# Unsplit fp32 products for part of the turned adjacency blocks, with layer-norm scaling moved to the scalar engine

A Trainium2 kernel in raw Bass, reviewed for correctness before it was run.

## The reference

~~~python
import numpy as np
import jax
import jax.numpy as jnp
def _softmax(x, axis=-1):
    return jax.nn.softmax(x, axis=axis)
def _gelu(x):
    return jax.nn.gelu(x, approximate=True)
def _silu(x):
    return jax.nn.silu(x)
def _sigmoid(x):
    return jax.nn.sigmoid(x)
def _layernorm(x, axis=-1, eps=1e-05):
    m = jnp.mean(x, axis=axis, keepdims=True)
    v = jnp.var(x, axis=axis, keepdims=True)
    return (x - m) / jnp.sqrt(v + eps)
def _scatter_add(tgt, idx, src, axis=0):
    return tgt.at[idx].add(src)
def _segment_sum(src, seg, n):
    return jax.ops.segment_sum(src, seg, n)
kernel_name = 'mk_adj_resnorm_d2_adj_r2_18570c'
def setup_inputs(seed: int=0):
    np.random.seed(seed)
    _w = jnp.asarray
    def _rec_inputs():
        import jax
        import jax.numpy as jnp
        _gk = jax.random.key(seed)
        x = -0.0005207 + 1.001 * jax.random.normal(jax.random.fold_in(_gk, 1), (4096, 128), jnp.float32)
        _a = jax.random.bernoulli(jax.random.fold_in(_gk, 2), 0.00390625, (4096, 4096))
        _a = jnp.logical_or(_a, jnp.swapaxes(_a, -1, -2))
        _a = jnp.logical_or(_a, jnp.eye(4096, dtype=bool))
        _af = _a.astype(jnp.float32)
        _af = _af * jax.random.uniform(jax.random.fold_in(_gk, 3), (4096, 4096), jnp.float32, 0.05, 5.41998)
        adj = _af
        return (x, adj)
    x, adj = _rec_inputs()
    def _L0_gnn_setup():
        import jax, jax.numpy as jnp
        import numpy as np
        N = 4096
        C = 128
        key = jax.random.key(seed)
        k1, k2, k3 = jax.random.split(key, 3)
        x = jax.random.normal(k1, (N, C), dtype=jnp.float32)
        evals = jax.random.uniform(k2, (N,), dtype=jnp.float32)
        evecs = jax.random.normal(k3, (N, N), dtype=jnp.float32)
        t = jnp.ones((1,), dtype=jnp.float32)
        return {'x': x, 'evals': evals, 'evecs': evecs, 't': t}
    _L0_gnn_all = _L0_gnn_setup()
    _L0_gnn_in = {k: v for k, v in _L0_gnn_all.items() if k in ('evals', 't')}
    del _L0_gnn_all
    def _L1_gnn_setup():
        import jax, jax.numpy as jnp
        import numpy as np
        key = jax.random.key(seed)
        k1, k2, k3, k4 = jax.random.split(key, 4)
        N, H = (4096, 128)
        inputs = jax.random.normal(k1, (N, H), dtype=jnp.float32)
        adj = jax.random.uniform(k2, (N, N), dtype=jnp.float32)
        W = jax.random.normal(k3, (H, H), dtype=jnp.float32)
        b = jax.random.normal(k4, (H,), dtype=jnpp.float32) if False else jax.random.normal(k4, (H,), dtype=jnp.float32)
        return {'inputs': inputs, 'adj': adj, 'W': W, 'b': b}
    _L1_gnn_all = _L1_gnn_setup()
    _L1_gnn_in = {k: v for k, v in _L1_gnn_all.items() if k in ('W', 'b')}
    del _L1_gnn_all
    return {'x': x, 'adj': adj, 'L0_gnn_evals': _L0_gnn_in['evals'], 'L0_gnn_t': _L0_gnn_in['t'], 'L1_gnn_W': _L1_gnn_in['W'], 'L1_gnn_b': _L1_gnn_in['b']}
def reference(x, adj, L0_gnn_evals, L0_gnn_t, L1_gnn_W, L1_gnn_b):
    import jax
    import jax.numpy as jnp
    def _L0_gnn_ref(x, evals, evecs, t):
        import jax, jax.numpy as jnp
        import numpy as np
        N = 4096
        C = 128
        t_eff = jnp.clip(t[0], 1e-08, None)
        x_spec = jnp.einsum('nk,nc->kc', evecs, x)
        coefs = jnp.exp(-evals * t_eff)[:, None]
        out = jnp.einsum('nk,kc->nc', evecs, coefs * x_spec)
        return out
    def _L1_gnn_ref(inputs, adj, W, b):
        import jax, jax.numpy as jnp
        import numpy as np
        N = adj.shape[0]
        adj_hat = adj + jnp.eye(N, dtype=adj.dtype)
        deg = jnp.sum(adj_hat, axis=1, keepdims=True)
        adj_norm = adj_hat / deg
        pre_sup = inputs @ W
        out = adj_norm @ pre_sup + b
        return jnp.tanh(out)
    x = _layernorm(x + _L0_gnn_ref(x, L0_gnn_evals, adj, L0_gnn_t), axis=-1)
    x = _layernorm(x + _L1_gnn_ref(x, adj, L1_gnn_W, L1_gnn_b), axis=-1)
    return x
_drawn_inputs = setup_inputs
def setup_inputs(seed=0):
    import zlib
    import numpy as np
    out = dict(_drawn_inputs(seed))
    spreads = {}
    factors = {}
    for name, (base, spread) in spreads.items():
        noise = np.random.default_rng([zlib.crc32(name.encode()), seed]).standard_normal(out[name].shape)
        drawn = base * np.exp(spread * noise) if base else spread * noise
        out[name] = jnp.asarray(drawn.astype(out[name].dtype))
    for name, factor in factors.items():
        out[name] = (out[name] * factor).astype(out[name].dtype)
    return out
~~~

## The kernel before

This version passed the check below.

~~~python
import concourse.bass as bass
from concourse import mybir
from contextlib import ExitStack
from dataclasses import dataclass
@dataclass(frozen=True)
class Load:
    group: int
    wide: int
    buf: int
@dataclass(frozen=True)
class Step:
    load: int
    last_of_load: bool
    group: int
    unit: int
    half: int
    spectral: bool
    graph: bool
    row: int
def spectral_then_graph_conv(nc, x, adj, evals, t, W, b, out):
    f32 = mybir.dt.float32
    f32r = mybir.dt.float32r
    ALU = mybir.AluOpType
    ACT = mybir.ActivationFunctionType
    P = 128
    N, C = x.shape
    assert C == P and N % (4 * P) == 0
    R = 4
    CW = 512
    NG = N // (R * P)
    NK = N // CW
    JB = CW // P
    NU = NG // 2
    PAIRS = 2 * NK
    LAST = NG - 1
    RING1 = 4
    RING = 6
    LAG = 3
    AHEAD = 2
    BUFS = 3
    EPS = 1e-5
    QP = 32
    QN = P // QP
    RB = CW // QP
    WQ = 2 * CW // QN
    assert NG == NK == 8 and JB == R == QN
    def wides2(g):
        newest = (g - 1) // 2 if g else NU - 1
        known = [u for u in range(NU) if 2 * u + 1 < g and u != newest]
        unknown = [u for u in range(NU) if 2 * u + 1 >= g and u != newest]
        order = []
        while known or unknown:
            if unknown:
                order.append(unknown.pop(0))
            if known:
                order.append(known.pop(0))
        return order + [newest]
    ROWS3 = [0, 7, 1, 6, 2, 5, 3, 4]
    LOADS = []
    WORK = []
    for g in range(NG):
        for u in wides2(g):
            LOADS.append(Load(g, u, u if g == 0 else (len(LOADS) - NU) % BUFS))
            units = (2 * u + 1, 2 * u) if 2 * u + 1 == g else (2 * u, 2 * u + 1)
            WORK.append([(f, True, f < g, -1) for f in units])
    for row, g in enumerate(ROWS3):
        for u in range(g // 2, NU):
            LOADS.append(Load(g, u, (len(LOADS) - NU) % BUFS))
            WORK.append([(f, False, True, row) for f in (2 * u, 2 * u + 1) if f >= g])
    NL = len(LOADS)
    STEP = [Step(n, w == WORK[n][-1] and half == 1, LOADS[n].group, w[0], half, w[1], w[2], w[3])
            for n in range(NL) for w in WORK[n] for half in range(2)]
    STEPS = len(STEP)
    BEFORE = [next((m for m in range(n - 1, -1, -1) if LOADS[m].buf == LOADS[n].buf), None) for n in range(NL)]
    LAST_STEP = [max(s for s in range(STEPS) if STEP[s].load == n) for n in range(NL)]
    def on_vector(s):
        if STEP[s].spectral:
            return s % 16 in (2, 5, 8, 11, 14) if STEP[s].group < 3 else s % 4 == 2
        return s % 7 in (2, 5)
    DVE_LO = [s for s in range(STEPS) if on_vector(s)]
    POOL_LO = [s for s in range(STEPS) if not on_vector(s)]
    LO_BY_DVE = {s: i + 1 for i, s in enumerate(DVE_LO)}
    LO_BY_POOL = {s: i + 1 for i, s in enumerate(POOL_LO)}
    LATE_POOL = [q for q in range(PAIRS) if q % 4 == 1]
    LATE_DVE = [q for q in range(PAIRS) if q % 4 != 1]
    END2 = [max(s for s in range(STEPS) if STEP[s].spectral and STEP[s].group == g) for g in range(NG)]
    END3 = [max(s for s in range(STEPS) if STEP[s].row == r) for r in range(NG)]
    FIRST = {}
    FIRST_GRAPH = {}
    for s in range(STEPS):
        FIRST.setdefault((STEP[s].group, STEP[s].row), s)
        if STEP[s].spectral and STEP[s].graph:
            FIRST_GRAPH.setdefault(STEP[s].group, s)
    POSITIONS = STEPS + LAG + 12
    def since2(p, g):
        return p - (END2[g] + LAG + 1)
    def since3(p, row):
        return p - (END3[row] + LAG + 1)
    def landed(n):
        return 16 * QN * sum(1 for m in range(n + 1) if LOADS[m].buf == LOADS[n].buf)
    def slot(s):
        return (s + RING1) % RING
    adj_x = adj.rearrange("(g p r) (k w) -> g k p r w", r=R, p=P, w=CW)
    x_n = x.rearrange("(g p r) c -> g p (r c)", p=P, r=R)
    adj_q = adj.rearrange("(v a e n) (u q w) -> v e u q n a w", v=NU, e=2, n=QP, q=QN, w=WQ)
    x_v = x.rearrange("(u a e h r) c -> u e a h (r c)", u=NU, e=2, h=QP // R, r=R)
    out_v = out.rearrange("(u a e h r) c -> u e a h (r c)", u=NU, e=2, h=QP // R, r=R)
    scratch = out[0:N // P].rearrange("a c -> (a c)")
    deg_by_tile = scratch.rearrange("(g p r) -> p g r", p=P, r=R)
    deg_by_group = scratch.rearrange("(u a e h r) -> u e a h r", u=NU, e=2, h=QP // R, r=R)
    def spread(a, m):
        return a.rearrange("p (i m) -> p m i", m=JB)[:, m]
    ctx = ExitStack()
    with ctx:
        def sb(name, shape, dt=f32):
            return ctx.enter_context(nc.sbuf_tensor(name, shape, dt))
        def sem(name):
            return ctx.enter_context(nc.semaphore(name))
        raw = sb("raw", [P, NK, R, CW])
        hi = sb("hi", [P, RING, 2 * CW], f32r)
        with nc.sbuf_tensor("vt", [P, RING, 2 * CW], f32) as vt:
            pass
        lo = sb("lo", [P, RING, 2 * CW], f32r)
        x_sb = sb("x_sb", [P, NG, R * C])
        s_hi = sb("s_hi", [P, N // P * C], f32r)
        with nc.sbuf_tensor("ev_t", [NU, 2 * CW], f32) as ev_t, nc.sbuf_tensor("ev_v", [NU, 2 * CW], f32) as ev_v:
            pass
        s_lo = sb("s_lo", [P, N // P * C], f32r)
        with nc.sbuf_tensor("xg_hi", [P, 2, R * C], f32r) as xg_hi, \
                nc.sbuf_tensor("xg_lo", [P, 2, R * C], f32r) as xg_lo, \
                nc.sbuf_tensor("spec", [P, 2, 2 * CW], f32) as spec, nc.sbuf_tensor("xn", [P, 2, R * C], f32) as xn:
            pass
        p_hi = sb("p_hi", [P, N // P * C], f32r)
        p_lo = sb("p_lo", [P, N // P * C], f32r)
        stage = sb("stage", [P, 2, CW])
        ident = sb("ident", [P, P])
        w_sb = sb("w_sb", [P, C])
        b_bc = sb("b_bc", [P, C])
        t_bc = sb("t_bc", [P, 1])
        neg_t = sb("neg_t", [P, 1])
        coef = sb("coef", [P, NK, JB])
        rsum = sb("rsum", [P, NG, R * NK])
        rows = sb("rows", [P, NG, R])
        deg = sb("deg", [P, NG, R])
        rdeg_tile = sb("rdeg_tile", [P, NG, R])
        rdeg = sb("rdeg", [P, NG, R])
        stats = sb("stats", [P, 2, R, 6])
        mv = sb("mv", [P, 2, R, 2])
        eps_sb = sb("eps_sb", [P, R])
        mhalf = sb("mhalf", [P, R])
        veps = sb("veps", [P, 2, R])
        rstd = sb("rstd", [P, 2, R])
        ps = ctx.enter_context(nc.psum_tensor("ps", [P, 8, CW], f32))
        def save(g):
            return raw[:, 2 * BUFS + g // R, g % R, :]
        def load_buffer(n):
            return raw[:, 2 * LOADS[n].buf:2 * LOADS[n].buf + 2].rearrange("p k r w -> p (k r w)")
        def acc2(g):
            return ps[:, g % 2, :]
        def acc3(g):
            return ps[:, 2 + g % 2, :]
        def acc_row(row):
            return ps[:, 4 + row % 4, :]
        raw_in = [sem(f"raw_in{k}") for k in range(NK)]
        block_in = [sem(f"block_in{u}") for u in range(NU)]
        xn_in = [sem("xn_in_even"), sem("xn_in_odd")]
        x_in = [sem("x_in_even"), sem("x_in_odd")]
        w_in, b_in, ev_in, t_in, deg_out, deg_in = map(sem, ("w_in", "b_in", "ev_in", "t_in", "deg_out", "deg_in"))
        stored = sem("stored")
        ident0, ident_ready, mhalf_ready, eps_ready = map(sem, ("ident0", "ident_ready", "mhalf_ready", "eps_ready"))
        negt_ready, ev_turned, evT_done, coef_ready = map(sem, ("negt_ready", "ev_turned", "evT_done", "coef_ready"))
        xhi_ready, x_ready = sem("xhi_ready"), sem("x_ready")
        hi1_ready, lo1_ready, pool_lo1_ready, mm1_done = map(sem, ("hi1_ready", "lo1_ready", "pool_lo1_ready", "mm1_done"))
        spec_out, sT_done, shi_ready, s_ready = map(sem, ("spec_out", "sT_done", "shi_ready", "s_ready"))
        vturned, hi_ready, lo_ready, pool_lo_ready, mm_done = map(
            sem, ("vturned", "hi_ready", "lo_ready", "pool_lo_ready", "mm_done"))
        acc_out, accT_done, h_ready, st2, mv2, ve2, rs2, x1_ready = map(
            sem, ("acc_out", "accT_done", "h_ready", "st2", "mv2", "ve2", "rs2", "x1_ready"))
        x1T_done, x1T_ready, xw_done, phi_ready, p_ready, saved = map(
            sem, ("x1T_done", "x1T_ready", "xw_done", "phi_ready", "p_ready", "saved"))
        deg_s, sum3, sumT_done, pre3, tanh_ready, y_ready, st3, mv3, ve3, rs3, out_ready = map(
            sem, ("deg_s", "sum3", "sumT_done", "pre3", "tanh_ready", "y_ready", "st3", "mv3", "ve3", "rs3", "out_ready"))
        def wait_lo1(eng, q):
            if q in LATE_POOL:
                eng.wait_ge(pool_lo1_ready, LATE_POOL.index(q) + 1)
            else:
                eng.wait_ge(lo1_ready, PAIRS * LAST + LATE_DVE.index(q) + 1)
        def wait_lo(eng, s):
            if on_vector(s):
                eng.wait_ge(lo_ready, LO_BY_DVE[s])
            else:
                eng.wait_ge(pool_lo_ready, LO_BY_POOL[s])
        def wait_slot(eng, s):
            if s >= RING:
                eng.wait_ge(mm_done, s - RING + 1)
            elif slot(s) < RING1:
                eng.wait_ge(mm1_done, PAIRS * LAST + PAIRS - RING1 + slot(s) + 1)
        def wait_buffer(eng, n):
            if BEFORE[n] is None:
                halves = range(4 * LOADS[n].buf, 4 * LOADS[n].buf + 4)
                wait_lo1(eng, max(q for q in halves if q in LATE_POOL))
                wait_lo1(eng, max(q for q in halves if q in LATE_DVE))
            else:
                eng.wait_ge(vturned, LAST_STEP[BEFORE[n]] + 1)
        def load_quarters(eng, n, quarters):
            ld = LOADS[n]
            for q in quarters:
                eng.dma_start(load_buffer(n)[q * QP:(q + 1) * QP].rearrange("p (a w) -> p a w", w=WQ),
                              adj_q[ld.group // 2, ld.group % 2, ld.wide, q]).then_inc(block_in[ld.buf], 16)
        blk = ctx.enter_context(nc.Block())
        @blk.sync
        def _(sp):
            def load1(src, k, freed=None, count=None):
                if freed is not None:
                    sp.compute_val(src.offset * 4)
                    sp.wait_ge(freed, count)
                sp.dma_start(raw[:, k], src).then_inc(raw_in[k], 16)
            def load_xn(v, par):
                sp.dma_start(xn[:, par, :], x_n[v]).then_inc(xn_in[par], 16)
            def visit1(v, par, v_index):
                for k in range(NK):
                    load1(adj_x[v_index, k], k, lo1_ready, (v - 1) * PAIRS + (2 * k + 2))
                    if k == 3 and par is not None:
                        sp.wait_ge(x_ready, v)
                        load_xn(v_index + 1, par)
            load_xn(0, 0)
            for k in range(NK):
                load1(adj_x[0, k], k)
                if k == 3:
                    load_xn(1, 1)
            with sp.Fori(0, NU - 1) as d:
                visit1(2 * d + 1, 0, 2 * d + 1)
                visit1(2 * d + 2, 1, 2 * d + 2)
            visit1(LAST, None, LAST)
            for n in range(NL):
                wait_buffer(sp, n)
                load_quarters(sp, n, (0, 1))
                g = n // NU
                if n % NU == NU - 1 and g < NG:
                    sp.dma_start(x_sb[:, g, :], x_v[g // 2, g % 2]).then_inc(x_in[g % 2], 16)
                if n == 2 * NU - 1:
                    sp.wait_ge(deg_s, 3)
                    sp.dma_start(deg_by_tile, rdeg_tile[:, :, :]).then_inc(deg_out, 16)
                if n == 3 * NU - 1:
                    sp.wait_ge(deg_out, 16)
                    for h in range(NG):
                        sp.dma_start(rdeg[:, h, :], deg_by_group[h // 2, h % 2]).then_inc(deg_in, 16)
        @blk.gpsimd
        def _(pool):
            nc.gpsimd.memset(ident[:, :], 0.0).then_inc(ident0, 1)
            pool.wait_ge(ident0, 1)
            nc.gpsimd.affine_select(out=ident[:, :], in_=ident[:, :], compare_op=ALU.not_equal, fill=1.0,
                                    base=0, pattern=[[-1, P]], channel_multiplier=1).then_inc(ident_ready, 1)
            nc.gpsimd.memset(mhalf[:, :], -0.5).then_inc(mhalf_ready, 1)
            nc.gpsimd.memset(eps_sb[:, :], EPS).then_inc(eps_ready, 1)
            pool.wait_ge(mhalf_ready, 1)
            pool.wait_ge(eps_ready, 1)
            for q in LATE_POOL:
                k, h = q // 2, q % 2
                pool.wait_ge(hi1_ready, PAIRS * LAST + (q + 1))
                nc.gpsimd.tensor_tensor(lo[:, q % RING1, :],
                                        raw[:, k, 2 * h:2 * h + 2, :].rearrange("p r n -> p (r n)"),
                                        hi[:, q % RING1, :].bitcast(f32), ALU.subtract).then_inc(pool_lo1_ready, 1)
            def inverse_deviation(par, n, mv_sem, ve_sem, rs_sem):
                pool.wait_ge(mv_sem, n + 1)
                nc.gpsimd.tensor_tensor(veps[:, par, :], mv[:, par, :, 1], eps_sb[:, :], ALU.add).then_inc(ve_sem, 1)
                pool.wait_ge(ve_sem, n + 1)
                nc.gpsimd.tensor_tensor(rstd[:, par, :], veps[:, par, :], mhalf[:, :], ALU.pow).then_inc(rs_sem, 1)
            for p in range(POSITIONS):
                if p < STEPS and not on_vector(p):
                    pool.wait_ge(hi_ready, p + 1)
                    nc.gpsimd.tensor_tensor(lo[:, slot(p), :], vt[:, slot(p), :], hi[:, slot(p), :].bitcast(f32),
                                            ALU.subtract).then_inc(pool_lo_ready, 1)
                for g in range(NG):
                    if since2(p, g) == 5:
                        inverse_deviation(g % 2, g, mv2, ve2, rs2)
                for row in range(NG):
                    if since3(p, row) == 7:
                        inverse_deviation(row % 2, row, mv3, ve3, rs3)
        @blk.scalar
        def _(act):
            act.dma_start(t_bc[:, :], t.rearrange("(a n) -> a n", a=1).to_broadcast([P, 1])).then_inc(t_in, 16)
            act.dma_start(ev_t[:, :], evals.rearrange("(u w) -> u w", u=NU)).then_inc(ev_in, 16)
            act.dma_start(w_sb[:, :], W).then_inc(w_in, 16)
            act.dma_start(b_bc[:, :], b.rearrange("(a n) -> a n", a=1).to_broadcast([P, C])).then_inc(b_in, 16)
            act.wait_ge(evT_done, 1)
            act.wait_ge(negt_ready, 1)
            nc.scalar.activation(coef[:, :, :].rearrange("p (u e) m -> p u (e m)", e=2),
                                 ps[:, 0, :2 * JB * NU].rearrange("p (c u) -> p u c", u=NU), ACT.Exp,
                                 scale=neg_t[:, 0:1]).then_inc(coef_ready, 1)
            def split_x(count, par):
                act.wait_ge(xn_in[par], 16 * count)
                nc.scalar.activation(xg_hi[:, par, :], xn[:, par, :], ACT.Copy).then_inc(xhi_ready, 1)
            def chunk1(v, k):
                act.wait_ge(raw_in[k], 16 * v + 16)
                for h in range(2):
                    q = 2 * k + h
                    if not (isinstance(v, int) and v == 0 and q < RING1):
                        act.wait_ge(mm1_done, PAIRS * v + (q - RING1 + 1))
                    for r in (2 * h, 2 * h + 1):
                        last = nc.scalar.activation(hi[:, q % RING1, (r % 2) * CW:(r % 2 + 1) * CW],
                                                    raw[:, k, r, :], ACT.Copy,
                                                    accum_out=rsum[:, v, r * NK + k:r * NK + k + 1])
                    last.then_inc(hi1_ready, 1)
            def visit1(v, par, next_count):
                for k in range(NK):
                    chunk1(v, k)
                    if k == NK // 2:
                        split_x(next_count, 1 - par)
            def hi_step(s):
                act.wait_ge(vturned, s + 1)
                wait_slot(act, s)
                nc.scalar.activation(hi[:, slot(s), :], vt[:, slot(s), :], ACT.Copy).then_inc(hi_ready, 1)
                more_loads(s)
            def more_loads(s):
                n = STEP[s].load
                if s == LAST_STEP[n] and n in BEFORE:
                    load_quarters(act, BEFORE.index(n), (2, 3))
            split_x(1, 0)
            visit1(0, 0, 1)
            with act.Fori(0, (NG - 2) // 2) as d:
                visit1(2 * d + 1, 1, d + 2)
                visit1(2 * d + 2, 0, d + 2)
            for i in range(NK + 4):
                if i < NK:
                    chunk1(LAST, i)
                if i >= 3 and i % 2 == 1 and i // 2 - 1 < NU:
                    wait_buffer(act, i // 2 - 1)
                    load_quarters(act, i // 2 - 1, (2, 3))
                if 0 <= (k := i - 4) < NK:
                    act.wait_ge(sT_done, k // 2 + 1)
                    if k == 0:
                        act.wait_ge(coef_ready, 1)
                    for jj in range(JB):
                        j = k * JB + jj
                        last = nc.scalar.activation(s_hi[:, j * C:(j + 1) * C], ps[:, k, jj * C:(jj + 1) * C],
                                                    ACT.Copy, scale=coef[:, k, jj:jj + 1])
                    last.then_inc(shi_ready, 1)
                if i >= NK + 2:
                    hi_step(i - NK - 2)
            def ending2(g, since):
                if since == 0:
                    act.wait_ge(mm_done, END2[g] + 1)
                    nc.scalar.activation(stage[:, 0, :], acc2(g), ACT.Copy).then_inc(acc_out, 1)
                if since == 8:
                    act.wait_ge(x1T_done, g + 1)
                    for r in range(R):
                        last = nc.scalar.activation(
                            stage[:, 1, :].rearrange("c (m q h r) -> c r q m h", m=JB, q=QN, r=R)[:, r],
                            acc2(g)[:, r * P:(r + 1) * P].rearrange("c (q m h) -> c q m h", q=QN, m=JB), ACT.Copy)
                    last.then_inc(x1T_ready, 1)
                if since == 10:
                    act.wait_ge(xw_done, g + 1)
                    nc.scalar.activation(p_hi[:, g * R * C:(g + 1) * R * C], acc2(g), ACT.Copy).then_inc(phi_ready, 1)
                    nc.scalar.activation(save(g), acc3(g), ACT.Copy).then_inc(saved, 1)
            def ending3(row, since):
                if since == 3:
                    act.wait_ge(pre3, row + 1)
                    nc.scalar.activation(acc_row(row), acc_row(row), ACT.Tanh).then_inc(tanh_ready, 1)
                if since == 9:
                    g = ROWS3[row]
                    act.wait_ge(out_ready, row + 1)
                    act.dma_start(out_v[g // 2, g % 2], x_sb[:, g, :]).then_inc(stored, 16)
            for p in range(AHEAD, POSITIONS):
                if p < STEPS:
                    hi_step(p)
                for g in range(NG):
                    ending2(g, since2(p, g))
                for row in range(NG):
                    ending3(row, since3(p, row))
            act.wait_ge(stored, 16 * NG)
        @blk.vector
        def _(dve):
            dve.wait_ge(t_in, 16)
            nc.vector.tensor_scalar(neg_t[:, :], t_bc[:, :], 1e-8, -1.0, ALU.max, ALU.mult).then_inc(negt_ready, 1)
            dve.wait_ge(ev_in, 16)
            for e in range(2):
                last = nc.vector.tensor_copy(
                    ev_v[:, e * CW:(e + 1) * CW].rearrange("u (m q i) -> u q m i", m=JB, q=QN),
                    ev_t[:, :].rearrange("u (q m e i) -> u e q m i", q=QN, m=JB, e=2)[:, e])
            last.then_inc(ev_turned, 1)
            def split_x(v, par):
                dve.wait_ge(xhi_ready, v + 1)
                nc.vector.tensor_tensor(xg_lo[:, par, :], xn[:, par, :], xg_hi[:, par, :].bitcast(f32),
                                        ALU.subtract).then_inc(x_ready, 1)
            def half1(v, k, h):
                q = 2 * k + h
                dve.wait_ge(hi1_ready, PAIRS * v + (q + 1))
                nc.vector.tensor_tensor(lo[:, q % RING1, :],
                                        raw[:, k, 2 * h:2 * h + 2, :].rearrange("p r n -> p (r n)"),
                                        hi[:, q % RING1, :].bitcast(f32), ALU.subtract).then_inc(lo1_ready, 1)
            def visit1(v, par):
                for k in range(NK):
                    half1(v, k, 0)
                    half1(v, k, 1)
                    if k == NK // 2:
                        split_x(v + 1, 1 - par)
            def turn_step(s):
                st = STEP[s]
                if st.half == 0:
                    dve.wait_ge(block_in[LOADS[st.load].buf], landed(st.load))
                wait_slot(dve, s)
                m = 2 * st.half
                nc.vector.transpose(
                    vt[:, slot(s), :].rearrange("p (m a i) -> p m a i", m=2, a=RB),
                    load_buffer(st.load).rearrange("p (a m e i) -> p e m a i", a=RB, m=JB, e=2)
                    [:, st.unit % 2, m:m + 2]).then_inc(vturned, 1)
            def lo_step(s):
                dve.wait_ge(hi_ready, s + 1)
                nc.vector.tensor_tensor(lo[:, slot(s), :], vt[:, slot(s), :], hi[:, slot(s), :].bitcast(f32),
                                        ALU.subtract).then_inc(lo_ready, 1)
            split_x(0, 0)
            for k in range(NK):
                half1(0, k, 0)
                half1(0, k, 1)
            split_x(1, 1)
            with dve.Fori(0, (NG - 2) // 2) as d:
                visit1(2 * d + 1, 1)
                visit1(2 * d + 2, 0)
            for i in range(NK + 4):
                for h in range(2):
                    if i < NK and 2 * i + h in LATE_DVE:
                        half1(LAST, i, h)
                if 0 <= (k := i - 2) < NK:
                    dve.wait_ge(mm1_done, PAIRS * LAST + 2 * k + 2)
                    u = k // 2
                    if u >= 2:
                        dve.wait_ge(sT_done, u - 1)
                    for e in range(2):
                        last = nc.vector.tensor_copy(
                            spec[:, u % 2, e * CW:(e + 1) * CW].rearrange("c (m q i) -> c q m i", m=JB, q=QN)
                            [:, 2 * (k % 2):2 * (k % 2) + 2],
                            ps[:, k, :].rearrange("c (q m e i) -> c e q m i", q=2, m=JB, e=2)[:, e])
                    last.then_inc(spec_out, 1)
                if 0 <= (k := i - 4) < NK:
                    dve.wait_ge(shi_ready, k + 1)
                    for jj in range(JB):
                        j = k * JB + jj
                        last = nc.vector.scalar_tensor_tensor(
                            out=s_lo[:, j * C:(j + 1) * C], in0=ps[:, k, jj * C:(jj + 1) * C],
                            scalar=coef[:, k, jj:jj + 1], in1=s_hi[:, j * C:(j + 1) * C].bitcast(f32),
                            op0=ALU.mult, op1=ALU.subtract)
                    last.then_inc(s_ready, 1)
                if i >= NK + 1:
                    turn_step(i - NK - 1)
            turn_step(3)
            assert not on_vector(0) and not on_vector(1)
            def degrees():
                nc.vector.tensor_reduce(rows[:, :, :], rsum[:, :, :].rearrange("p g (r k) -> p (g r) k", k=NK),
                                        mybir.AxisListType.X, ALU.add).then_inc(deg_s, 1)
                dve.wait_ge(deg_s, 1)
                nc.vector.tensor_scalar_add(deg[:, :, :], rows[:, :, :], 1.0).then_inc(deg_s, 1)
                dve.wait_ge(deg_s, 2)
                nc.vector.reciprocal(rdeg_tile[:, :, :], deg[:, :, :]).then_inc(deg_s, 1)
            def row_stats(src, par, st_sem):
                for r in range(R):
                    last = nc.vector.bn_stats(stats[:, par, r, :], src[:, r * C:(r + 1) * C])
                last.then_inc(st_sem, 1)
            def mean_and_var(par, n, st_sem, mv_sem):
                dve.wait_ge(st_sem, n + 1)
                for r in range(R):
                    last = nc.vector.bn_aggr(mv[:, par, r, :], stats[:, par, r, :])
                last.then_inc(mv_sem, 1)
            def normalise(dst, src, par, n, rs_sem, done):
                dve.wait_ge(rs_sem, n + 1)
                for r in range(R):
                    last = nc.vector.tensor_scalar(dst[:, r * C:(r + 1) * C], src[:, r * C:(r + 1) * C],
                                                   mv[:, par, r, 0:1], rstd[:, par, r:r + 1], ALU.subtract, ALU.mult)
                last.then_inc(done, 1)
            def ending2(g, since):
                par = g % 2
                if since == 2:
                    dve.wait_ge(accT_done, g + 1)
                    dve.wait_ge(x_in[par], 16 * (g // 2 + 1))
                    nc.vector.tensor_tensor(acc2(g), acc2(g), x_sb[:, g, :], ALU.add).then_inc(h_ready, 1)
                if since == 3:
                    dve.wait_ge(h_ready, g + 1)
                    row_stats(acc2(g), par, st2)
                if since == 4:
                    mean_and_var(par, g, st2, mv2)
                if since == 6:
                    normalise(x_sb[:, g, :], acc2(g), par, g, rs2, x1_ready)
                if since == 11:
                    dve.wait_ge(phi_ready, g + 1)
                    nc.vector.tensor_tensor(p_lo[:, g * R * C:(g + 1) * R * C], acc2(g),
                                            p_hi[:, g * R * C:(g + 1) * R * C].bitcast(f32), ALU.subtract)\
                        .then_inc(p_ready, 1)
            def ending3(row, since):
                g, par = ROWS3[row], row % 2
                if since == 0:
                    dve.wait_ge(mm_done, END3[row] + 1)
                    dve.wait_ge(saved, g + 1)
                    dve.wait_ge(xw_done, NG)
                    if row >= 2:
                        dve.wait_ge(sumT_done, row - 1)
                    nc.vector.tensor_tensor(stage[:, par, :], acc_row(row), save(g), ALU.add).then_inc(sum3, 1)
                if since == 2:
                    dve.wait_ge(sumT_done, row + 1)
                    dve.wait_ge(deg_in, 16 * NG)
                    for r in range(R):
                        last = nc.vector.scalar_tensor_tensor(
                            out=acc_row(row)[:, r * C:(r + 1) * C], in0=acc_row(row)[:, r * C:(r + 1) * C],
                            scalar=rdeg[:, g, r:r + 1], in1=b_bc[:, :], op0=ALU.mult, op1=ALU.add)
                    last.then_inc(pre3, 1)
                if since == 4:
                    dve.wait_ge(tanh_ready, row + 1)
                    nc.vector.tensor_tensor(acc_row(row), acc_row(row), x_sb[:, g, :], ALU.add).then_inc(y_ready, 1)
                if since == 5:
                    dve.wait_ge(y_ready, row + 1)
                    row_stats(acc_row(row), par, st3)
                if since == 6:
                    mean_and_var(par, row, st3, mv3)
                if since == 8:
                    normalise(x_sb[:, g, :], acc_row(row), par, row, rs3, out_ready)
            dve.wait_ge(b_in, 16)
            for p in range(AHEAD, POSITIONS):
                if p + AHEAD < STEPS:
                    turn_step(p + AHEAD)
                if p < STEPS and on_vector(p):
                    lo_step(p)
                if p == PAIRS // 2:
                    degrees()
                for g in range(NG):
                    ending2(g, since2(p, g))
                for row in range(NG):
                    ending3(row, since3(p, row))
        @blk.tensor
        def _(pe):
            pe.wait_ge(ident_ready, 1)
            pe.wait_ge(ev_in, 16)
            pe.wait_ge(ev_turned, 1)
            for c in range(2 * JB):
                last = nc.tensor.transpose(ps[:, 0, c * NU:(c + 1) * NU], ev_v[:, c * P:(c + 1) * P], ident[:NU, :NU])
            last.then_inc(evT_done, 1)
            pe.wait_ge(coef_ready, 1)
            def chunk1(v, k, par, first, final):
                for h in range(2):
                    q = 2 * k + h
                    if final:
                        wait_lo1(pe, q)
                    else:
                        pe.wait_ge(lo1_ready, PAIRS * v + (q + 1))
                    for r in (2 * h, 2 * h + 1):
                        xh, xl = (a[:, par, r * C:(r + 1) * C] for a in (xg_hi, xg_lo))
                        ah, al = (a[:, q % RING1, (r % 2) * CW:(r % 2 + 1) * CW] for a in (hi, lo))
                        nc.tensor.matmul(ps[:, k, :], xh, ah, start=first and r == 0, stop=False)
                        nc.tensor.matmul(ps[:, k, :], xh, al, start=False, stop=False)
                        last = nc.tensor.matmul(ps[:, k, :], xl, ah, start=False, stop=final and r == R - 1)
                    last.then_inc(mm1_done, 1)
            def visit1(v, par, first=False):
                pe.wait_ge(x_ready, v + 1)
                for k in range(NK):
                    chunk1(v, k, par, first, False)
            def spectrum(u):
                pe.wait_ge(spec_out, 2 * u + 2)
                for c in range(2 * JB):
                    last = nc.tensor.transpose(ps[:, 2 * u + c // JB, c % JB * C:(c % JB + 1) * C],
                                               spec[:, u % 2, c * P:(c + 1) * P], ident[:, :])
                last.then_inc(sT_done, 1)
            def product(out_t, v_hi, v_lo, j, s, jj, start, stop):
                vh, vl = (a[:, j * C:(j + 1) * C] for a in (v_hi, v_lo))
                ah, al = (a[:, slot(s), jj * CW:(jj + 1) * CW] for a in (hi, lo))
                nc.tensor.matmul(out_t, vh, ah, start=start, stop=False)
                nc.tensor.matmul(out_t, vh, al, start=False, stop=False)
                return nc.tensor.matmul(out_t, vl, ah, start=False, stop=stop)
            def products(s):
                st = STEP[s]
                g = st.group
                first = FIRST[g, st.row] == s
                final = s == (END2[g] if st.spectral else END3[st.row])
                wait_lo(pe, s)
                if st.spectral and g == 0:
                    pe.wait_ge(s_ready, st.unit + 1)
                if st.spectral and first and g >= 2:
                    pe.wait_ge(p_ready, g - 1)
                if st.graph:
                    pe.wait_ge(p_ready, st.unit + 1)
                if st.spectral and FIRST_GRAPH.get(g) == s and g >= 2:
                    pe.wait_ge(saved, g - 1)
                if not st.spectral and first and st.row >= 4:
                    pe.wait_ge(out_ready, st.row - 3)
                for jj in range(2):
                    j = st.unit * JB + 2 * st.half + jj
                    if st.spectral:
                        last = product(acc2(g), s_hi, s_lo, j, s, jj, first and jj == 0, final and jj == 1)
                    if st.graph and st.spectral:
                        last = product(acc3(g), p_hi, p_lo, j, s, jj, FIRST_GRAPH[g] == s and jj == 0, False)
                    if not st.spectral:
                        last = product(acc_row(st.row), p_hi, p_lo, j, s, jj, first and jj == 0, final and jj == 1)
                last.then_inc(mm_done, 1)
            visit1(0, 0, first=True)
            with pe.Fori(0, (NG - 2) // 2) as d:
                visit1(2 * d + 1, 1)
                visit1(2 * d + 2, 0)
            pe.wait_ge(x_ready, NG)
            for k in range(NK):
                chunk1(LAST, k, 1, False, True)
                if k >= 3 and k % 2 == 1:
                    spectrum(k // 2 - 1)
            spectrum(NU - 1)
            def ending2(g, since):
                if since == 1:
                    pe.wait_ge(acc_out, g + 1)
                    for r in range(R):
                        last = nc.tensor.transpose(acc2(g)[:, r * C:(r + 1) * C], spread(stage[:, 0, :], r), ident[:, :])
                    last.then_inc(accT_done, 1)
                if since == 7:
                    pe.wait_ge(x1_ready, g + 1)
                    for r in range(R):
                        last = nc.tensor.transpose(acc2(g)[:, r * P:(r + 1) * P], x_sb[:, g, r * C:(r + 1) * C],
                                                   ident[:, :])
                    last.then_inc(x1T_done, 1)
                if since == 9:
                    pe.wait_ge(x1T_ready, g + 1)
                    for m in range(JB):
                        nc.tensor.matmul(acc2(g)[:, m * C:(m + 1) * C], stage[:, 1, m * P:(m + 1) * P], w_sb[:, :],
                                         start=True, stop=True)
                    nc.tensor.matmul(acc3(g), w_sb[:, :], stage[:, 1, :].rearrange("c (m q i) -> c q m i", m=JB, q=QN),
                                     start=g == 0, stop=True).then_inc(xw_done, 1)
            def ending3(row, since):
                if since == 1:
                    pe.wait_ge(sum3, row + 1)
                    for r in range(R):
                        last = nc.tensor.transpose(acc_row(row)[:, r * C:(r + 1) * C], spread(stage[:, row % 2, :], r),
                                                   ident[:, :])
                    last.then_inc(sumT_done, 1)
            pe.wait_ge(w_in, 16)
            for p in range(AHEAD, POSITIONS):
                if 0 <= p - LAG < STEPS:
                    products(p - LAG)
                for g in range(NG):
                    ending2(g, since2(p, g))
                for row in range(NG):
                    ending3(row, since3(p, row))
_INS = ['x', 'adj', 'L0_gnn_evals', 'L0_gnn_t', 'L1_gnn_W', 'L1_gnn_b']
def kernel(**inputs):
    import numpy as _np
    import concourse.bacc as _bacc
    from concourse import mybir as _mybir
    from concourse.bass_utils import run_bass_kernel_spmd as _run
    nc = _bacc.Bacc("TRN2", target_bir_lowering=False, num_devices=1)
    arrays, args = {}, []
    for name in _INS:
        a = _np.ascontiguousarray(inputs[name])
        arrays[f"in_{name}_dram"] = a
        args.append(nc.dram_tensor(f"in_{name}_dram", a.shape, _mybir.dt.from_np(a.dtype), kind="ExternalInput").ap())
    shape = arrays["in_x_dram"].shape
    args.append(nc.dram_tensor("out_0_dram", shape, _mybir.dt.float32, kind="ExternalOutput").ap())
    spectral_then_graph_conv(nc, *args)
    r = _run(nc, [arrays], core_ids=[0])
    return r.results[0]["out_0_dram"]
~~~

## The change

The change takes work off the hi/lo split. For half 1 of units 4 to 7, in the first three spectral groups and in every graph row, the tensor engine multiplies the turned fp32 block `vt` directly by an fp32 copy of the stationary operand kept in `full`. The remaining split steps are shared out again between the vector and pool engines, and `hi_ready` now counts split steps only. The normalisation becomes one ScalarE `Identity` activation with scale `rstd` and bias `-mean*rstd`; the vector engine supplies `neg_mean` and the pool engine supplies `shift`.

~~~diff
--- before.py
+++ after.py
@@ -72,14 +72,20 @@
             for n in range(NL) for w in WORK[n] for half in range(2)]
     STEPS = len(STEP)
     BEFORE = [next((m for m in range(n - 1, -1, -1) if LOADS[m].buf == LOADS[n].buf), None) for n in range(NL)]
     LAST_STEP = [max(s for s in range(STEPS) if STEP[s].load == n) for n in range(NL)]
+    WHOLE_FROM = NK // 2
+    def whole(s):
+        st = STEP[s]
+        return st.half == 1 and st.unit >= WHOLE_FROM and (st.group < 3 or not st.spectral)
+    SPLIT = [s for s in range(STEPS) if not whole(s)]
+    SPLIT_COUNT = {s: i + 1 for i, s in enumerate(SPLIT)}
     def on_vector(s):
-        if STEP[s].spectral:
-            return s % 16 in (2, 5, 8, 11, 14) if STEP[s].group < 3 else s % 4 == 2
-        return s % 7 in (2, 5)
-    DVE_LO = [s for s in range(STEPS) if on_vector(s)]
-    POOL_LO = [s for s in range(STEPS) if not on_vector(s)]
+        if not STEP[s].spectral:
+            return False
+        return SPLIT_COUNT[s] % 4 == 0 if STEP[s].group < 3 else s % 4 == 2
+    DVE_LO = [s for s in SPLIT if on_vector(s)]
+    POOL_LO = [s for s in SPLIT if not on_vector(s)]
     LO_BY_DVE = {s: i + 1 for i, s in enumerate(DVE_LO)}
     LO_BY_POOL = {s: i + 1 for i, s in enumerate(POOL_LO)}
     LATE_POOL = [q for q in range(PAIRS) if q % 4 == 1]
     LATE_DVE = [q for q in range(PAIRS) if q % 4 != 1]
@@ -131,8 +137,9 @@
                 nc.sbuf_tensor("spec", [P, 2, 2 * CW], f32) as spec, nc.sbuf_tensor("xn", [P, 2, R * C], f32) as xn:
             pass
         p_hi = sb("p_hi", [P, N // P * C], f32r)
         p_lo = sb("p_lo", [P, N // P * C], f32r)
+        full = sb("full", [P, NK - WHOLE_FROM, 2 * C])
         stage = sb("stage", [P, 2, CW])
         ident = sb("ident", [P, P])
         w_sb = sb("w_sb", [P, C])
         b_bc = sb("b_bc", [P, C])
@@ -149,8 +156,10 @@
         eps_sb = sb("eps_sb", [P, R])
         mhalf = sb("mhalf", [P, R])
         veps = sb("veps", [P, 2, R])
         rstd = sb("rstd", [P, 2, R])
+        neg_mean = sb("neg_mean", [P, 2, R])
+        shift = sb("shift", [P, 2, R])
         ps = ctx.enter_context(nc.psum_tensor("ps", [P, 8, CW], f32))
         def save(g):
             return raw[:, 2 * BUFS + g // R, g % R, :]
         def load_buffer(n):
@@ -173,14 +182,15 @@
         hi1_ready, lo1_ready, pool_lo1_ready, mm1_done = map(sem, ("hi1_ready", "lo1_ready", "pool_lo1_ready", "mm1_done"))
         spec_out, sT_done, shi_ready, s_ready = map(sem, ("spec_out", "sT_done", "shi_ready", "s_ready"))
         vturned, hi_ready, lo_ready, pool_lo_ready, mm_done = map(
             sem, ("vturned", "hi_ready", "lo_ready", "pool_lo_ready", "mm_done"))
-        acc_out, accT_done, h_ready, st2, mv2, ve2, rs2, x1_ready = map(
-            sem, ("acc_out", "accT_done", "h_ready", "st2", "mv2", "ve2", "rs2", "x1_ready"))
+        acc_out, accT_done, h_ready, st2, mv2, ag2, ve2, pw2, rs2, x1_ready = map(
+            sem, ("acc_out", "accT_done", "h_ready", "st2", "mv2", "ag2", "ve2", "pw2", "rs2", "x1_ready"))
         x1T_done, x1T_ready, xw_done, phi_ready, p_ready, saved = map(
             sem, ("x1T_done", "x1T_ready", "xw_done", "phi_ready", "p_ready", "saved"))
-        deg_s, sum3, sumT_done, pre3, tanh_ready, y_ready, st3, mv3, ve3, rs3, out_ready = map(
-            sem, ("deg_s", "sum3", "sumT_done", "pre3", "tanh_ready", "y_ready", "st3", "mv3", "ve3", "rs3", "out_ready"))
+        deg_s, sum3, sumT_done, pre3, tanh_ready, y_ready = map(
+            sem, ("deg_s", "sum3", "sumT_done", "pre3", "tanh_ready", "y_ready"))
+        st3, mv3, ag3, ve3, pw3, rs3, out_ready = map(sem, ("st3", "mv3", "ag3", "ve3", "pw3", "rs3", "out_ready"))
         def wait_lo1(eng, q):
             if q in LATE_POOL:
                 eng.wait_ge(pool_lo1_ready, LATE_POOL.index(q) + 1)
             else:
@@ -260,24 +270,27 @@
                 pool.wait_ge(hi1_ready, PAIRS * LAST + (q + 1))
                 nc.gpsimd.tensor_tensor(lo[:, q % RING1, :],
                                         raw[:, k, 2 * h:2 * h + 2, :].rearrange("p r n -> p (r n)"),
                                         hi[:, q % RING1, :].bitcast(f32), ALU.subtract).then_inc(pool_lo1_ready, 1)
-            def inverse_deviation(par, n, mv_sem, ve_sem, rs_sem):
+            def inverse_deviation(par, n, mv_sem, ve_sem, pw_sem, rs_sem):
                 pool.wait_ge(mv_sem, n + 1)
                 nc.gpsimd.tensor_tensor(veps[:, par, :], mv[:, par, :, 1], eps_sb[:, :], ALU.add).then_inc(ve_sem, 1)
                 pool.wait_ge(ve_sem, n + 1)
-                nc.gpsimd.tensor_tensor(rstd[:, par, :], veps[:, par, :], mhalf[:, :], ALU.pow).then_inc(rs_sem, 1)
+                nc.gpsimd.tensor_tensor(rstd[:, par, :], veps[:, par, :], mhalf[:, :], ALU.pow).then_inc(pw_sem, 1)
+                pool.wait_ge(pw_sem, n + 1)
+                nc.gpsimd.tensor_tensor(shift[:, par, :], neg_mean[:, par, :], rstd[:, par, :], ALU.mult)\
+                    .then_inc(rs_sem, 1)
             for p in range(POSITIONS):
-                if p < STEPS and not on_vector(p):
-                    pool.wait_ge(hi_ready, p + 1)
+                if p < STEPS and not whole(p) and not on_vector(p):
+                    pool.wait_ge(hi_ready, SPLIT_COUNT[p])
                     nc.gpsimd.tensor_tensor(lo[:, slot(p), :], vt[:, slot(p), :], hi[:, slot(p), :].bitcast(f32),
                                             ALU.subtract).then_inc(pool_lo_ready, 1)
                 for g in range(NG):
                     if since2(p, g) == 5:
-                        inverse_deviation(g % 2, g, mv2, ve2, rs2)
+                        inverse_deviation(g % 2, g, mv2, ve2, pw2, rs2)
                 for row in range(NG):
                     if since3(p, row) == 7:
-                        inverse_deviation(row % 2, row, mv3, ve3, rs3)
+                        inverse_deviation(row % 2, row, mv3, ve3, pw3, rs3)
         @blk.scalar
         def _(act):
             act.dma_start(t_bc[:, :], t.rearrange("(a n) -> a n", a=1).to_broadcast([P, 1])).then_inc(t_in, 16)
             act.dma_start(ev_t[:, :], evals.rearrange("(u w) -> u w", u=NU)).then_inc(ev_in, 16)
@@ -308,10 +321,11 @@
                     if k == NK // 2:
                         split_x(next_count, 1 - par)
             def hi_step(s):
                 act.wait_ge(vturned, s + 1)
-                wait_slot(act, s)
-                nc.scalar.activation(hi[:, slot(s), :], vt[:, slot(s), :], ACT.Copy).then_inc(hi_ready, 1)
+                if not whole(s):
+                    wait_slot(act, s)
+                    nc.scalar.activation(hi[:, slot(s), :], vt[:, slot(s), :], ACT.Copy).then_inc(hi_ready, 1)
                 more_loads(s)
             def more_loads(s):
                 n = STEP[s].load
                 if s == LAST_STEP[n] and n in BEFORE:
@@ -334,15 +348,28 @@
                     for jj in range(JB):
                         j = k * JB + jj
                         last = nc.scalar.activation(s_hi[:, j * C:(j + 1) * C], ps[:, k, jj * C:(jj + 1) * C],
                                                     ACT.Copy, scale=coef[:, k, jj:jj + 1])
+                    if k >= WHOLE_FROM:
+                        for jj in (2, 3):
+                            last = nc.scalar.activation(full[:, k - WHOLE_FROM, (jj - 2) * C:(jj - 1) * C],
+                                                        ps[:, k, jj * C:(jj + 1) * C], ACT.Copy,
+                                                        scale=coef[:, k, jj:jj + 1])
                     last.then_inc(shi_ready, 1)
                 if i >= NK + 2:
                     hi_step(i - NK - 2)
+            def normalise(src, par, g, n, rs_sem, done):
+                act.wait_ge(rs_sem, n + 1)
+                for r in range(R):
+                    last = nc.scalar.activation(x_sb[:, g, r * C:(r + 1) * C], src[:, r * C:(r + 1) * C], ACT.Identity,
+                                                bias=shift[:, par, r:r + 1], scale=rstd[:, par, r:r + 1])
+                last.then_inc(done, 1)
             def ending2(g, since):
                 if since == 0:
                     act.wait_ge(mm_done, END2[g] + 1)
                     nc.scalar.activation(stage[:, 0, :], acc2(g), ACT.Copy).then_inc(acc_out, 1)
+                if since == 6:
+                    normalise(acc2(g), g % 2, g, g, rs2, x1_ready)
                 if since == 8:
                     act.wait_ge(x1T_done, g + 1)
                     for r in range(R):
                         last = nc.scalar.activation(
@@ -351,15 +378,18 @@
                     last.then_inc(x1T_ready, 1)
                 if since == 10:
                     act.wait_ge(xw_done, g + 1)
                     nc.scalar.activation(p_hi[:, g * R * C:(g + 1) * R * C], acc2(g), ACT.Copy).then_inc(phi_ready, 1)
+                    if g >= WHOLE_FROM:
+                        nc.scalar.activation(full[:, g - WHOLE_FROM, :], acc2(g)[:, 2 * C:4 * C], ACT.Copy)
                     nc.scalar.activation(save(g), acc3(g), ACT.Copy).then_inc(saved, 1)
             def ending3(row, since):
                 if since == 3:
                     act.wait_ge(pre3, row + 1)
                     nc.scalar.activation(acc_row(row), acc_row(row), ACT.Tanh).then_inc(tanh_ready, 1)
-                if since == 9:
+                if since == 8:
                     g = ROWS3[row]
+                    normalise(acc_row(row), row % 2, g, row, rs3, out_ready)
                     act.wait_ge(out_ready, row + 1)
                     act.dma_start(out_v[g // 2, g % 2], x_sb[:, g, :]).then_inc(stored, 16)
             for p in range(AHEAD, POSITIONS):
                 if p < STEPS:
@@ -405,9 +435,9 @@
                     vt[:, slot(s), :].rearrange("p (m a i) -> p m a i", m=2, a=RB),
                     load_buffer(st.load).rearrange("p (a m e i) -> p e m a i", a=RB, m=JB, e=2)
                     [:, st.unit % 2, m:m + 2]).then_inc(vturned, 1)
             def lo_step(s):
-                dve.wait_ge(hi_ready, s + 1)
+                dve.wait_ge(hi_ready, SPLIT_COUNT[s])
                 nc.vector.tensor_tensor(lo[:, slot(s), :], vt[:, slot(s), :], hi[:, slot(s), :].bitcast(f32),
                                         ALU.subtract).then_inc(lo_ready, 1)
             split_x(0, 0)
             for k in range(NK):
@@ -443,9 +473,9 @@
                     last.then_inc(s_ready, 1)
                 if i >= NK + 1:
                     turn_step(i - NK - 1)
             turn_step(3)
-            assert not on_vector(0) and not on_vector(1)
+            assert not (whole(0) or on_vector(0) or whole(1) or on_vector(1))
             def degrees():
                 nc.vector.tensor_reduce(rows[:, :, :], rsum[:, :, :].rearrange("p g (r k) -> p (g r) k", k=NK),
                                         mybir.AxisListType.X, ALU.add).then_inc(deg_s, 1)
                 dve.wait_ge(deg_s, 1)
@@ -455,19 +485,15 @@
             def row_stats(src, par, st_sem):
                 for r in range(R):
                     last = nc.vector.bn_stats(stats[:, par, r, :], src[:, r * C:(r + 1) * C])
                 last.then_inc(st_sem, 1)
-            def mean_and_var(par, n, st_sem, mv_sem):
+            def mean_and_var(par, n, st_sem, ag_sem, mv_sem):
                 dve.wait_ge(st_sem, n + 1)
                 for r in range(R):
                     last = nc.vector.bn_aggr(mv[:, par, r, :], stats[:, par, r, :])
-                last.then_inc(mv_sem, 1)
-            def normalise(dst, src, par, n, rs_sem, done):
-                dve.wait_ge(rs_sem, n + 1)
-                for r in range(R):
-                    last = nc.vector.tensor_scalar(dst[:, r * C:(r + 1) * C], src[:, r * C:(r + 1) * C],
-                                                   mv[:, par, r, 0:1], rstd[:, par, r:r + 1], ALU.subtract, ALU.mult)
-                last.then_inc(done, 1)
+                last.then_inc(ag_sem, 1)
+                dve.wait_ge(ag_sem, n + 1)
+                nc.vector.tensor_scalar(neg_mean[:, par, :], mv[:, par, :, 0], -1.0, None, ALU.mult).then_inc(mv_sem, 1)
             def ending2(g, since):
                 par = g % 2
                 if since == 2:
                     dve.wait_ge(accT_done, g + 1)
@@ -476,11 +502,9 @@
                 if since == 3:
                     dve.wait_ge(h_ready, g + 1)
                     row_stats(acc2(g), par, st2)
                 if since == 4:
-                    mean_and_var(par, g, st2, mv2)
-                if since == 6:
-                    normalise(x_sb[:, g, :], acc2(g), par, g, rs2, x1_ready)
+                    mean_and_var(par, g, st2, ag2, mv2)
                 if since == 11:
                     dve.wait_ge(phi_ready, g + 1)
                     nc.vector.tensor_tensor(p_lo[:, g * R * C:(g + 1) * R * C], acc2(g),
                                             p_hi[:, g * R * C:(g + 1) * R * C].bitcast(f32), ALU.subtract)\
@@ -508,16 +532,14 @@
                 if since == 5:
                     dve.wait_ge(y_ready, row + 1)
                     row_stats(acc_row(row), par, st3)
                 if since == 6:
-                    mean_and_var(par, row, st3, mv3)
-                if since == 8:
-                    normalise(x_sb[:, g, :], acc_row(row), par, row, rs3, out_ready)
+                    mean_and_var(par, row, st3, ag3, mv3)
             dve.wait_ge(b_in, 16)
             for p in range(AHEAD, POSITIONS):
                 if p + AHEAD < STEPS:
                     turn_step(p + AHEAD)
-                if p < STEPS and on_vector(p):
+                if p < STEPS and not whole(p) and on_vector(p):
                     lo_step(p)
                 if p == PAIRS // 2:
                     degrees()
                 for g in range(NG):
@@ -557,8 +579,11 @@
                     last = nc.tensor.transpose(ps[:, 2 * u + c // JB, c % JB * C:(c % JB + 1) * C],
                                                spec[:, u % 2, c * P:(c + 1) * P], ident[:, :])
                 last.then_inc(sT_done, 1)
             def product(out_t, v_hi, v_lo, j, s, jj, start, stop):
+                if whole(s):
+                    return nc.tensor.matmul(out_t, full[:, STEP[s].unit - WHOLE_FROM, jj * C:(jj + 1) * C],
+                                            vt[:, slot(s), jj * CW:(jj + 1) * CW], start=start, stop=stop)
                 vh, vl = (a[:, j * C:(j + 1) * C] for a in (v_hi, v_lo))
                 ah, al = (a[:, slot(s), jj * CW:(jj + 1) * CW] for a in (hi, lo))
                 nc.tensor.matmul(out_t, vh, ah, start=start, stop=False)
                 nc.tensor.matmul(out_t, vh, al, start=False, stop=False)
@@ -567,9 +592,12 @@
                 st = STEP[s]
                 g = st.group
                 first = FIRST[g, st.row] == s
                 final = s == (END2[g] if st.spectral else END3[st.row])
-                wait_lo(pe, s)
+                if whole(s):
+                    pe.wait_ge(vturned, s + 1)
+                else:
+                    wait_lo(pe, s)
                 if st.spectral and g == 0:
                     pe.wait_ge(s_ready, st.unit + 1)
                 if st.spectral and first and g >= 2:
                     pe.wait_ge(p_ready, g - 1)
~~~

## The check

The check is the build for the chip, then a run in the instruction-level simulator with its race detector on. The run must end, and the outputs must be finite and agree with the reference within bounds. The ways it can end:

A. it passes
B. a data race: two accesses to the same memory (SBUF, PSUM or DRAM) that nothing orders, a PSUM bank conflict among them
C. a semaphore race: a wait that different increments can meet, or an increment or clear that is not ordered with a wait and can change what the wait sees
D. deadlock or hang: instructions wait on each other for ever, whether the build finds the cycle, the simulator stops, or the run times out
E. NaN or inf turns up in an output or on the way
F. wrong values: finite, but they differ from the reference by more than the check allows
G. a read of memory that was never written or still holds another tile's data, or an access out of bounds
H. the build refuses the kernel: no space, an operand or instruction that the hardware rules do not allow, or a check of the builder such as low-precision accumulation
I. the chip stops the program with an error

## The review, before the run

**Step counts.** A spectral group has 16 steps, so `END2[g] = 16g+15`. The graph rows add 72 steps. `hi_ready` rises only for non-whole steps, and both consumers wait on `SPLIT_COUNT[s]`. `DVE_LO` and `POOL_LO` are drawn from `SPLIT`. Every `on_vector` call is guarded by `not whole`, so a missing dictionary key cannot be looked up. Steps 0 and 1 are neither whole nor on the vector engine. `vturned` and `mm_done` still rise once per step.

**`vt` read by PE.** `vt` shares its bytes with `lo`, but no `lo` is written for a whole step. PE waits `vturned >= s+1`. The slot is overwritten at s+6 only after `mm_done >= s+1`. Safe.

**`full`, spectral contents.** `shi_ready` now sits on the last `full` write. It leads to `s_ready`, which PE awaits in group 0. Groups 0 to 2 read it, and no graph product there is whole because its unit is below 2. The overwrite begins at group 4, after `xw_done >= 5`. Safe.

**`full`, graph contents.** The write follows the `phi_ready` increment and carries no increment itself, so for g=7 `p_ready` does not cover it.
- For g=7 the write is at ACT position 141.
- The first reader of `full[:, 3]` is step 143.
- PE first consumes step 142, whose pool subtraction waits on `hi_step(142)`, and ACT issues that after the write.

The read is therefore ordered transitively. Earlier units have more slack.

**PSUM bank of `acc2(g)`: least trust.** After `phi_ready`, ACT reads `acc2(g)[:, 2*C:4*C]` for `full`, while DVE may read the same bank for `p_lo`.
- For g=4,5,6, DVE reaches `p_lo` at position 16g+30. It first runs `lo_step` there (94, 110 and 126 are all 2 mod 4), which waits for an ACT instruction after the `full` read. Ordered.
- For g=7 the position is 142, a graph step, where `on_vector` is false. No semaphore orders the two reads.

Both are reads, so no data changes. The Trainium skill's PSUM page says that ACT and DVE reads of one bank and quadrant collide if simultaneous. In time they are apart. DVE first needs `turn_step(144)`, hence `mm_done >= 139`, hence PE's six matmuls of step 138, issued after `xw_done`. It then performs a 1024-element transpose. ACT needs only about 1 µs after `xw_done` for both copies. A detector that demands ordering of bank reads would still object.

**Bank reuse.** PE's group g waits `p_ready >= g-1`, and its own `lo` waits put it after ACT's `full` read of group g-2. Graph rows from 4 onward wait `out_ready`, now raised by ACT after its last bank read. Safe.

**Normalisation chain.** `ag` guards `mv` before `neg_mean`; `mv2`/`mv3` guard both for pool; `pw` guards `rstd` before `shift`; `rs` guards ACT. Reuse by parity is safe in phase 2 through ACT, `acc_out`, `accT_done` and DVE. In phase 3 it is safe because `tanh_ready` of row n+2 follows ACT's normalise of row n: END3 is at least 16 apart, against offsets 7 and 12. `x_sb` writes follow DVE's reads through `mv`, and the store waits on `out_ready`.

**Deadlock.** ACT waits `rs2` at END2+10. It needs pool at +9, DVE at +8 and PE at +7, none of which waits on that ACT instruction. Phase 3 has the same margin: ACT +12, pool +11, DVE +10.

**Build and numerics.** SBUF use is about 208,500 bytes, below about 212,800. fp32 matmuls of 512 columns and fp32 additions to an f32r group already occur at `acc3`. No first step is whole, so `start` is correct; `stop` is passed. Scale and bias are [P,1] fp32. Scale-then-shift loses little because row means are small against the deviations.

Chances: A 63, B 26, C 1, D 3, E 1, F 2, G 1, H 2, I 1.

Forecast: A.

## The result

The version failed with a data race.

~~~text
PsumBankConflict: PSUM bank conflict (core 0): DVE READ(ps) and the earlier Activation READ(ps) both use PSUM bank 1, partitions 0-31, and nothing orders them: the earlier instruction is Activation instruction #603 and engine DVE is only synchronized with Activation instructions through #602. Two engines may not access one 2048-byte PSUM bank within the same 32-partition quadrant at the same time, reads included and whether or not their bytes overlap (here partitions 0-127 on Activation and 0-127 on DVE): the bank is one single-ported RAM per partition and the hardware does not arbitrate. On trn2 the NEFF runs to completion and NRT reports TRAINIUM_NC_ERROR_TYPE_PSUM_COLLISION (NRT_EXEC_COMPLETED_WITH_ERR, code 1004), a colliding read can return corrupted data and a colliding Activation or DVE write is mostly dropped; measured for every pairing of a PE write, an Activation read or write and a DVE read or write in one block, clean across quadrants and across banks. Order the two with a semaphore wait, or put them on different banks. (neuron-cc's scheduler fences such pairs, in a pass concourse does not run; Tile serializes the accesses to each PSUM bank.)
Prior Instruction I-2152 : ACT Activation out=[dt.float32@full_set+768:[[1024, 128], [1, 256]]] in=[dt.float32@ps_set+768:[[4096, 128], [1, 256]], 0, 1, 0] func=ActivationFunctionType.Copy 
Current Instruction I-3231 : DVE TensorTensor wait:S[phi_ready]>=8 out=[dt.float32r@p_lo_set+3584:[[4096, 128], [1, 512]]] in=[dt.float32@ps_set+512:[[4096, 128], [1, 512]], dt.float32@p_hi_set+3584:[[4096, 128], [1, 512]]] op=AluOpType.subtract  update:S[p_ready]++1
~~~

## The repair

A later version passed the same check. Against the failing version:

~~~diff
--- before.py
+++ after.py
@@ -378,9 +378,9 @@
                     last.then_inc(x1T_ready, 1)
                 if since == 10:
                     act.wait_ge(xw_done, g + 1)
-                    nc.scalar.activation(p_hi[:, g * R * C:(g + 1) * R * C], acc2(g), ACT.Copy).then_inc(phi_ready, 1)
                     if g >= WHOLE_FROM:
                         nc.scalar.activation(full[:, g - WHOLE_FROM, :], acc2(g)[:, 2 * C:4 * C], ACT.Copy)
+                    nc.scalar.activation(p_hi[:, g * R * C:(g + 1) * R * C], acc2(g), ACT.Copy).then_inc(phi_ready, 1)
                     nc.scalar.activation(save(g), acc3(g), ACT.Copy).then_inc(saved, 1)
             def ending3(row, since):
                 if since == 3:
~~~

## Why

The fault is in `ending2` on the scalar engine at `since == 10`. The `p_hi` copy of `acc2(g)` carries `.then_inc(phi_ready, 1)`. For `g >= WHOLE_FROM` the change adds, after it, `nc.scalar.activation(full[:, g - WHOLE_FROM, :], acc2(g)[:, 2 * C:4 * C], ACT.Copy)`, a second read of the same bank with no increment of its own.

The vector engine's `since == 11` branch waits `dve.wait_ge(phi_ready, g + 1)` and then reads `acc2(g)` for `p_lo`. That wait covers the `p_hi` copy and nothing after it.

The message names group 7:
- The wait is `S[phi_ready]>=8`, which is g + 1.
- `p_lo_set+3584` is 7 × 512, and `full_set+768` is 3 × 256, the slice for g = 7.
- `acc2(7)` is PSUM bank 1, because 7 % 2 is 1.

The message says DVE is synchronized with Activation only through #602, and the conflicting read is #603. That matches the code, where the `full` copy directly follows the copy that carries `phi_ready`.

Group 7 is the exposed case because of what else DVE waits for. `since == 11` falls at position 16g + 30. For g = 4, 5, 6 these positions are 94, 110 and 126. All are 2 mod 4 in spectral groups past 2, so DVE first runs `lo_step` there. Its `hi_ready` wait is met by an ACT `hi_step` at that position, one after the `full` copy at 16g + 29. Those groups are ordered, though only by accident.

For g = 7 the position is 142, a graph step. The changed `on_vector` returns `False` for every non-spectral step, so DVE runs no `lo_step`. The old rule, `s % 7 in (2, 5)`, would have chosen step 142 (142 % 7 = 2) and supplied the missing edge; that mixture was not run.

Of DVE's other waits at that position, the one that reaches furthest along ACT is in `turn_step(144)`, which needs `mm_done` at 139 (its `block_in` wait reaches back to loads that ACT issued at step 135). That reaches PE's step 138 and, through it, ACT only around positions 138 to 139. The `full` copy for g = 7 is at ACT position 141.

The repair moves the `full` copy in front of the `p_hi` copy. ACT works in order, so the increment on `p_hi` now comes after both reads of the bank, and DVE's existing wait covers both. This rules out an overlap and does not merely silence the check. It also places the `full` write before `phi_ready`, and so before the `p_ready` that PE awaits for graph products. Before, for g = 7, that order came from PE's `lo` wait for step 142. The price is that `phi_ready` rises one 256-column copy later for four groups.

The following `save(g)` copy can stay where it is: it reads `acc3(g)`, bank 3 for g = 7. The direct fp32 products, the `SPLIT_COUNT` bookkeeping and the new normalisation are left as they were in the version that passed.

The evidence does not settle whether the two reads would overlap in real time. No earlier group was reported, which agrees with the accidental ordering of g = 4 to 6, but no separate run isolates it.

## On a chip

The order is missing in the program itself, and the Trainium skill's PSUM page reports that a ScalarE read and a VectorE read of one bank and quadrant at the same time raise `PSUM_COLLISION` (status 1004) and mostly return wrong data. Harm on a chip is therefore possible whenever the two reads overlap; whether they would here depends on engine timing, which no run shows.

## The review in hindsight

The review found the exact pair. It named the `full` copy and the `p_lo` read of one bank, showed that `lo_step` orders g = 4, 5, 6, and wrote of g = 7: "No semaphore orders the two reads." It then chose A.

The step that went wrong is "In time they are apart", built on six matmuls and a transpose against about 1 µs of ACT copies. That estimate assumed ACT reaches its two copies promptly once `xw_done` rises, and for g = 7 no line of code makes DVE wait for the second copy before its `p_lo` read. The review even added that "A detector that demands ordering of bank reads would still object". The check ran with a race detector, and case B lists a PSUM bank conflict, so that sentence should have decided the forecast.

"Both are reads, so no data changes" leaned the same way, although the PSUM page the review cites counts reads against reads and reports wrong data from colliding reads.

Its counts concern parts that the repair leaves unchanged, and the repaired version passed. Its tracing of `full` through step 142 and its PSUM reuse checks fit the printed code, but the repair moves the `full` copy that they concern, so that pass does not test them by itself.

## What to carry to other kernels

When an instruction is added after the one that carries a semaphore increment, check every waiter on that semaphore: that increment does not order the added instruction, even if it only reads. In PSUM, order all accesses by two engines to one bank and quadrant, reads included, and do not accept an estimate of timing in place of a wait. When work is moved between engines, look for orderings that existed only through the waits of the moved work, and test the last group, where the schedule changes phase.
